# A change to a kernel

A Trainium2 kernel in Tile for eight cores. Each change is traced through the code before it is run; then its result is given, and at the end why.

## The inputs

From the reference program:

~~~python
kernel_name = 'mk_conv_seq_d4_conv_nhwc64_106bd7'
~~~

The reference program's inputs, by name, type and shape, before any split over the cores:

~~~text
x: bfloat16 [4, 64, 64, 64]
L0_conv_Wq: bfloat16 [64, 64]
L0_conv_bq: bfloat16 [64]
L0_conv_Wk: bfloat16 [64, 64]
L0_conv_bk: bfloat16 [64]
L0_conv_Wv: bfloat16 [64, 64]
L0_conv_bv: bfloat16 [64]
L0_conv_gamma: bfloat16 [1]
L1_conv_ln1_g: bfloat16 [64]
L1_conv_ln1_b: bfloat16 [64]
L1_conv_pw1_w: bfloat16 [64, 256]
L1_conv_pw1_b: bfloat16 [256]
L1_conv_dw_w: bfloat16 [3, 3, 1, 256]
L1_conv_dw_b: bfloat16 [256]
L1_conv_sca_w: bfloat16 [128, 128]
L1_conv_sca_b: bfloat16 [128]
L1_conv_pw2_w: bfloat16 [128, 64]
L1_conv_pw2_b: bfloat16 [64]
L1_conv_beta: bfloat16 [1, 1, 1, 64]
L1_conv_ln2_g: bfloat16 [64]
L1_conv_ln2_b: bfloat16 [64]
L1_conv_pw3_w: bfloat16 [64, 256]
L1_conv_pw3_b: bfloat16 [256]
L1_conv_pw4_w: bfloat16 [128, 64]
L1_conv_pw4_b: bfloat16 [64]
L1_conv_gamma: bfloat16 [1, 1, 1, 64]
L3_conv_g_W: bfloat16 [64, 32]
L3_conv_g_b: bfloat16 [32]
L3_conv_phi_W: bfloat16 [64, 32]
L3_conv_phi_b: bfloat16 [32]
L3_conv_theta_W: bfloat16 [64, 32]
L3_conv_theta_b: bfloat16 [32]
L3_conv_w_W: bfloat16 [32, 64]
L3_conv_w_b: bfloat16 [64]
L3_conv_gamma: bfloat16 [64]
L3_conv_beta: bfloat16 [64]
~~~

## The kernel

This version passes the check below. Parts that the changes do not touch are left out, as marked.

~~~python
import numpy as np
import ml_dtypes
import concourse.bass as bass
from concourse import mybir
F32 = mybir.dt.float32
BF = mybir.dt.bfloat16
AF = mybir.ActivationFunctionType
ALU = mybir.AluOpType
# ... lines 9 to 14 stand in the diff
def input_shard_spec():
    return {}
def _consts():
    bf = ml_dtypes.bfloat16
    eye = np.eye(128, dtype=np.float32)
    C = np.eye(64, dtype=np.float32) - 1.0 / 64
    I64 = np.eye(64, dtype=np.float32)
# ... lines 22 to 54 left out
def kernel(tc, ins, outs):
    nc = tc.nc
    V, S, P, T = nc.vector, nc.scalar, nc.gpsimd, nc.tensor
# ... lines 58 to 65 left out
    with ExitStack() as es:
        cp = es.enter_context(tc.sbuf_pool(name="cp", bufs=1))
        wp = es.enter_context(tc.sbuf_pool(name="wp", bufs=2))
        ep = es.enter_context(tc.sbuf_pool(name="ep", bufs=1))
        pp = es.enter_context(tc.psum_pool(name="pp", bufs=1))
# ... lines 71 to 73 left out
        Etiles = [ep.tile([128, 4096], BF, name=f"E{i}") for i in range(NE)]
        EPS = [pp.tile([128, 2, 512], F32, name=f"eps{i}") for i in range(2)]
        TPS = [pp.tile([128, 512], F32, name=f"tp{i}") for i in range(4)]
        POOLS = {"E": Etiles, "eps": EPS, "tp": TPS}
        class Slot:
# ... lines 79 to 91 left out
            def h(s, *shape):
                a = s.t.bitcast(BF)
                n = int(np.prod(shape))
                if len(shape) == 1:
                    return a[:, 0:n]
                names = "abcd"[:len(shape)]
                return a[:, 0:n].rearrange("p (%s) -> p %s" % (" ".join(names), " ".join(names)),
                                           **{c: v for c, v in zip(names, shape)})
        class Node:
# ... lines 101 to 107 stand in the diff
            n.acq, n.rel = list(acq), list(rel)
# ... lines 109 to 114 stand in the diff
        def list_schedule(t0):
            free = {k: list(range(len(v))) for k, v in POOLS.items()}
            for n in reversed(nodes):
                n.rank = getattr(n, "rank", 0.0) + n.cost
                for d in n.deps:
                    w = n.rank + (0.0 if d.eng == n.eng and d.eng in "TS" else d.lat)
                    d.rank = max(getattr(d, "rank", 0.0), w)
            for n in nodes:
                n.prio = -n.rank
# ... lines 124 to 128 left out
            for n in nodes:
                left[n.idx] = len(n.deps)
                for d in n.deps:
                    succ[d.idx].append(n)
                avail[n.idx] = max(t0, n.at)
            cand = {}
            for n in nodes:
                cand.setdefault(n.eng, [])
                eng_t[n.eng] = t0
                if not left[n.idx]:
                    cand[n.eng].append(n)
            order, t, done, pe_mode = [], t0, 0, [None]
            while done < len(nodes):
                while rel_at and rel_at[0][0] <= t + 1e-9:
                    _, k, i = rel_at.pop(0)
                    free[k].append(i)
                progress = False
                for e in cand:
# ... lines 147 to 149 left out
                    for n in cand[e]:
# ... lines 151 to 157 left out
                        key = n.prio
# ... lines 159 to 196 left out
        XL, XT, XO, QT, VB = {}, {}, {}, {}, {}
        K = {}
# ... lines 199 to 205 left out
        def ctile(name, shape, dt=BF):
            t = cp.tile(shape, dt, name=name)
            K[name] = t
            return t
# ... lines 210 to 215 left out
        cst = ctile("cst", [128, 418])
# ... lines 217 to 232 left out
        def ld(name, shape, pieces, eng=None, dt=BF):
            t = K[name] if name in K else ctile(name, shape, dt)
            for o, i in pieces(t):
                if eng is None:
                    N("P", 0.52, lambda o=o, i=i: P.dma_start(out=o, in_=i), prio=3)
                else:
                    eng.dma_start(out=o, in_=i)
            return t
        dww = ins["L1_conv_dw_w"]
        H2 = [slice(0, 64), slice(64, 128)]
        L1 = lambda k: ins["L1_conv_" + k]
        ld("w1d", [128, 256], lambda t: [(t[h, :], L1("pw1_w")[:, :]) for h in H2], nc.sync)
        ld("g1d", [128, 1], lambda t: [(t[h, :], L1("ln1_g")[:].unsqueeze(1)) for h in H2])
        ld("dwA", [128, 3, 128], lambda t: [(t[H2[i], :, :], _pb(dww[:, i, 0, 0:128], 64)) for i in range(2)], nc.sync)
        ld("dwB", [128, 3, 128], lambda t: [(t[H2[i], :, :], _pb(dww[:, i + 1, 0, 128:256], 64)) for i in range(2)], nc.sync)
        ld("dwL", [128, 3, 128], lambda t: [(t[H2[0], :, :], _pb(dww[:, 0, 0, 128:256], 64)), (t[H2[1], :, :], _pb(dww[:, 2, 0, 0:128], 64))], nc.sync)
        ld("lnb", [64, 2], lambda t: [(t[:, 0:1], L1("ln1_b")[:].unsqueeze(1)), (t[:, 1:2], L1("ln2_b")[:].unsqueeze(1))])
        ld("rows", [1, 256], lambda t: [(t[:], L1("pw1_b")[:].unsqueeze(0))])
        ld("b3c", [128, 2], lambda t: [(t[:, :], L1("pw3_b")[:].rearrange("(a p) -> p a", a=2))])
        ld("w3d", [128, 256], lambda t: [(t[h, :], L1("pw3_w")[:, :]) for h in H2], nc.sync)
        ld("g2d", [128, 1], lambda t: [(t[h, :], L1("ln2_g")[:].unsqueeze(1)) for h in H2])
        for nm, w in (("mrow", 128), ("taps", 512)):
            V.memset(ctile(nm, [128, w])[:], 0.0)
        ld("mrow", [128, 128], lambda t: [p for hh in range(2) for p in (
            (t[64 * hh:64 * hh + 9, :], dww[:, :, 0, 128 - 128 * hh:256 - 128 * hh].rearrange("a b o -> (a b) o")),
            (t[64 * hh + 9:64 * hh + 10, :], L1("dw_b")[128 - 128 * hh:256 - 128 * hh].unsqueeze(0)))], nc.sync)
# ... lines 259 to 261 left out
        ld("scb", [128, 1], lambda t: [(t[:], L1("sca_b")[:].unsqueeze(1))])
        ld("w24", [128, 2, 64], lambda t: [(t[:, 0, :], L1("pw2_w")[:, :]), (t[:, 1, :], L1("pw4_w")[:, :])], nc.sync)
        ld("bg", [128, 2, 64], lambda t: [(t[:, 0, :], _pb(L1("beta")[0, 0, 0, :], 128)), (t[:, 1, :], _pb(L1("gamma")[0, 0, 0, :], 128))], nc.sync)
        ld("b24", [128, 2, 64], lambda t: [(t[:, 0, :], _pb(L1("pw2_b")[:], 128)), (t[:, 1, :], _pb(L1("pw4_b")[:], 128))])
        ld("wl3", [128, 3, 32], lambda t: [(t[h, i, :], ins[f"L3_conv_{k}_W"][:, :]) for i, k in enumerate(("theta", "phi", "g")) for h in H2], nc.sync)
        ld("tb", [128, 1], lambda t: [(t[32 * g:32 * g + 32, :], ins["L3_conv_theta_b"][:].unsqueeze(1)) for g in range(4)])
        wwp16 = ctile("wwp16", [34, 64])
        V.memset(wwp16[:], 0.0)
# ... lines 270 to 275 stand in the diff
        xts = [ctile(f"xt{i}", [128, 32, 64]) for i in range(NB)]
        snds = [ctile("snd", [128, 33, 64])] * 2
        XHs = [ctile(f"XH{i}", [128, 9, 66]) for i in range(2)]
        atts = [ctile(f"att{i}", [128, 128]) for i in range(2)]
        agss = [ctile(f"ags{i}", [128, 264]) for i in range(2)]
        ones = ctile("ones", [1, 16])
        m2s = ctile("m2s", [64, 34], F32)
        w3p = ctile("w3p", [128, 2, 256])
        wtp = ctile("wtp", [128, 2, 128])
        wpg = ctile("wpg", [128, 2, 2, 32])
        V.memset(snds[0][64:128, 32, :], 0.0)
        for i in range(2):
            V.memset(XHs[i][:, :, 0:66:65], 0.0)
            V.memset(atts[i][:], 0.0)
            V.memset(agss[i][:], 0.0)
            V.memset(agss[i][:, 128:264].rearrange("p (k f) -> p k f", k=4)[:, :, 32:33], 1.0)
        V.memset(ones[:], 1.0)
        for t in (m2s, w3p, wtp, wpg):
            V.memset(t[:], 0.0)
        exp_n = {}
        def fold_qk():
            s1, s2 = Slot("tp"), Slot("tp")
# ... lines 298 to 301 left out
            n = N("T", 0.3, f1, acq=[s1])
            def f2():
                wqkT = ctile("wqkT", [64, 2, 2, 64])
                V.tensor_copy(out=wqkT[:], in_=s1.h(2, 64)[0:64].unsqueeze(2).to_broadcast([64, 2, 2, 64]))
            n = N("V", 0.3, f2, [n], rel=[s1])
            def f3():
                fl = K["wqkT"][:].rearrange("p i d c -> p i (d c)")
# ... lines 309 to 311 left out
            n = N("T", 0.2, f3, [n], acq=[s2])
            def f4():
                AA = ctile("AA", [128, 128])
                V.tensor_copy(out=AA[:], in_=s2.t[:, 0:128])
                for t in (wv, bv):
                    V.tensor_scalar(out=t[:], in0=t[:], scalar1=K["gam0"][:, 0:1], scalar2=None, op0=ALU.mult)
                bqk = ctile("bqk", [128, 1], F32)
                V.tensor_copy(out=bqk[:], in_=s2.t[:, 128:129])
            return N("V", 0.3, f4, [n], rel=[s2])
        def prep(b, qk, at):
            cur["prio"] = -0.3
            s = Slot("tp")
            def f():
                pt = s.h(5, 64)
                for j in range(5):
                    T.transpose(pt[:, j, :], XL[b][:, 2 * j:2 * j + 2, :].rearrange("p a c -> p (a c)"), idb[0:64, 0:64])
            n = N("T", 0.3, f, acq=[s], at=at)
            def f():
                XT[b] = xts[b]
                XO[b] = ctile(f"xo{b}", [128, 5, 64])
                V.tensor_copy(out=XO[b][:], in_=s.h(5, 64))
            n = N("V", 0.3, f, [n], rel=[s])
            def f():
                bcast(XT[b][:].rearrange("p (r a) h -> p r (a h)", r=8), XO[b][:, 0:4, :].rearrange("p a h -> p (a h)"))
# ... lines 336 to 340 left out
                def f(par=par, s=s, hs=hs):
                    pq = s.t
                    T.matmul(pq[:, 0:256], K["AA"][hs, :], XO[b][hs, 0:4, :], start=True, stop=True)
                    for i in range(2):
                        T.matmul(pq[:, 256 + 64 * i:320 + 64 * i], XO[b][hs, 2 * i:2 * i + 2, :], wv[hs, :], start=True, stop=True)
                m = N("T", 0.3, f, [n, qk], acq=[s])
                def g(par=par, s=s):
                    if par == 0:
                        QT[b] = ctile(f"qt{b}", [128, 4, 128])
                    V.tensor_scalar(out=QT[b][:, 2 * par:2 * par + 2, :], in0=s.t[:, 0:256].rearrange("p (a b) -> p a b", a=2),
                                    scalar1=K["bqk"][:, 0:1], scalar2=None, op0=ALU.add)
                m1 = N("V", 0.35, g, [m] + qn)
                def g(par=par, s=s):
                    if par == 0:
                        VB[b] = ctile(f"vb{b}", [128, 4, 64])
                    V.tensor_tensor(out=VB[b][:, 2 * par:2 * par + 2, :], in0=s.t[:, 256:384].rearrange("p (a b) -> p a b", a=2),
                                    in1=bv[:].unsqueeze(1).to_broadcast([128, 2, 64]), op=ALU.add)
# ... lines 358 to 364 left out
        def setup():
# ... lines 366 to 368 left out
            def f(dst, w, gk):
                def go():
                    t = ctile(dst, [128, 3, 128])
                    for dh in range(3):
                        V.scalar_tensor_tensor(out=t[:, dh, :], in0=w, scalar=g["g1d"][:, 0:1], in1=g[gk][:, dh, :], op0=ALU.mult, op1=ALU.mult)
                return go
# ... lines 375 to 401 left out
            def go():
                for hh in range(2):
                    V.tensor_tensor(out=g["mrow"][64 * hh:64 * hh + 9, :], in0=s.t[64 * hh:64 * hh + 9, 0:128], in1=g["mrow"][64 * hh:64 * hh + 9, :], op=ALU.mult)
                b3 = ctile("b3", [128, 2], F32)
                V.tensor_tensor(out=b3[:], in0=s.t[:, 256:258], in1=g["b3c"][:], op=ALU.add)
            out_.append(N("V", 0.6, go, [n], rel=[s]))
            def go():
                w24, bg = g["w24"], g["bg"]
                w2f = ctile("w2f", [128, 64], F32)
                V.tensor_tensor(out=w2f[:], in0=w24[:, 0, :], in1=bg[:, 0, :], op=ALU.mult)
                w2m = ctile("w2m", [128, 1], F32)
                V.tensor_reduce(out=w2m[:], in_=w2f[:], axis=AX.X, op=ALU.add)
                V.tensor_scalar(out=w2m[:], in0=w2m[:], scalar1=-1.0 / 64, scalar2=None, op0=ALU.mult)
                w2ic = ctile("w2ic", [128, 128])
                V.tensor_copy(out=w2ic[:, 0:64], in_=w2f[:])
                V.tensor_scalar(out=w2ic[:, 64:128], in0=w2f[:], scalar1=w2m[:, 0:1], scalar2=None, op0=ALU.add)
                w2b = ctile("w2b", [128, 128])
                V.tensor_scalar(out=w2b[:], in0=w2ic[:], scalar1=g["scb"][:, 0:1], scalar2=None, op0=ALU.mult)
                w4g = ctile("w4g", [128, 64])
                V.tensor_tensor(out=w4g[:], in0=w24[:, 1, :], in1=bg[:, 1, :], op=ALU.mult)
                V.tensor_scalar(out=g["scw"][:], in0=g["scw"][:], scalar1=1.0 / 4096, scalar2=None, op0=ALU.mult)
            out_.append(N("V", 1.4, go, at=AT))
            def go():
                b24, bg = g["b24"], g["bg"]
                bf_ = ctile("bf_", [128, 2, 64], F32)
                V.tensor_tensor(out=bf_[:], in0=b24[:], in1=bg[:], op=ALU.mult)
                bm = ctile("bm", [128, 1], F32)
                V.tensor_reduce(out=bm[:], in_=bf_[:, 0, :], axis=AX.X, op=ALU.add)
                V.tensor_scalar(out=bm[:], in0=bm[:], scalar1=-1.0 / 64, scalar2=None, op0=ALU.mult)
                bcen = ctile("bcen", [128, 64], F32)
                V.tensor_scalar(out=bcen[:], in0=bf_[:, 0, :], scalar1=bm[:, 0:1], scalar2=None, op0=ALU.add)
                bx2 = ctile("bx2", [128, 64], F32)
                V.tensor_tensor(out=bx2[:], in0=bf_[:, 0, :], in1=bf_[:, 1, :], op=ALU.add)
            out_.append(N("V", 1.0, go, at=AT))
            def go():
                wl3 = g["wl3"]
                for hh in range(2):
# ... lines 439 to 444 stand in the diff
            return out_
        ED, S0, AGR, TH, X4, Y1 = {}, {}, {}, {}, {}, {}
        prev = {"T": None, "S": None}
# ... lines 448 to 454 stand in the diff
                S.activation(eview(), s.t, AF.Exp, **kw())
            m = N("S", cost, f, [n, prev["S"]], rel=[s], prio=0)
            prev["S"] = m
            exp_n[key, i] = m
        def l0_exps(b, p):
            ED[b] = [Slot("E") for _ in range(4)]
            for i in range(16):
                mt, k = i // 4, i % 4
                def mm(pe, mt=mt, k=k):
                    if mt == 0 and k == 0:
                        S0[b] = wp.tile([128, 4, 4], F32, name="s4")
                    for par in range(2):
                        T.matmul(pe[:, par, :], QT[b][H2[par], mt, :], XT[b][H2[par], 8 * k:8 * k + 8, :], start=True, stop=True)
                deps = ([p["q"][0]] if mt < 2 else [p["q"][1]]) + p["tr"]
                exp_chunk((0, b), i, mm, deps, [ED[b][mt]] if k == 0 else [],
                          lambda mt=mt, k=k: ED[b][mt].t.rearrange("p (a n) -> p a n", a=2)[:, :, 512 * k:512 * k + 512],
                          lambda mt=mt, k=k: dict(accum_out=S0[b][:, mt, k:k + 1]), 1.04)
        EL = {}
        def l3_exps(b, dep):
            EL[b] = [Slot("E") for _ in range(4)]
            for i in range(16):
                r, kp = i // 2, i % 2
                def mm(pe, r=r, kp=kp):
                    for kk in range(2):
                        ks = slice(32 * (2 * kp + kk), 32 * (2 * kp + kk) + 32)
                        T.matmul(pe[:, kk, :], AGR[b][ks, r, 0:128], TH[b][ks, :], start=True, stop=True)
                exp_chunk((3, b), i, mm, dep, [EL[b][i // 4]] if i % 4 == 0 else [],
                          lambda i=i: EL[b][i // 4].t.rearrange("p (q n) -> p q n", q=4)[:, i % 4, :].rearrange("p (a n) -> p a n", a=2),
# ... lines 483 to 499 left out
        def bcast(dst, src, **kw):
            cc, sem = CC["cc"], CC["sems"].pop(0)
            inc = cc.remote_dma_broadcast_einops(dst, src, remote_sem=sem, **(kw or dict(repeat="R p f -> S p R f")))
            cc.wait_inc(sem, inc, acquire=[dst])
        def chain(eng, items, n):
            for c, f in items:
                n = N(eng, c, f, [n])
            return n
        def rsqrt(D, dst, v, n_, tag, n, mask=None):
            def a0():
                D["ri"] = wp.tile([128, n_], mybir.dt.int32, name="ri" + tag, bufs=3)
                D["rt"] = wp.tile([128, n_], F32, name="rt" + tag, bufs=3)
                D[dst] = wp.tile([128, n_], F32, name="rd" + tag, bufs=3)
# ... lines 513 to 517 left out
            for it in range(2):
                def b0():
                    V.tensor_tensor(out=D["rt"][:], in0=y(), in1=y(), op=ALU.mult)
                def b1(it=it):
                    V.scalar_tensor_tensor(out=D["rt"][:], in0=D["rt"][:], scalar=-0.5, in1=D[v][:], op0=ALU.mult, op1=ALU.mult)
                    if it == 1 and mask is not None:
                        V.tensor_tensor(out=y(), in0=y(), in1=mask[:], op=ALU.mult)
                def b2(it=it):
                    o = D[dst][:] if it == 1 else y()
                    V.scalar_tensor_tensor(out=o, in0=D["rt"][:], scalar=1.5, in1=y(), op0=ALU.add, op1=ALU.mult)
                items += [(0.075, b0), (0.075 if it < 1 or mask is None else 0.15, b1), (0.075, b2)]
            return chain("V", items, n)
        def lnorm(D, s, view, n_, out_name, n, rel, mask=None, bias=None):
            t = str(n_)
            def a():
                D["xc"] = wp.tile([128, n_, 64], BF, name="xc" + t, bufs=2)
                if bias is None:
                    V.tensor_copy(out=D["xc"][:], in_=view())
                else:
                    V.tensor_tensor(out=D["xc"][:], in0=view(), in1=K[bias][:].unsqueeze(1).to_broadcast([128, n_, 64]), op=ALU.add)
            n = N("V", 0.09 + 0.065 * n_, a, [n], rel=rel)
            def b_():
                D["sq"] = wp.tile([128, n_, 64], BF, name="sq" + t, bufs=2)
                V.tensor_tensor(out=D["sq"][:], in0=D["xc"][:], in1=D["xc"][:], op=ALU.mult)
            def c():
                D["vr"] = wp.tile([128, n_], F32, name="vr" + t, bufs=3)
                V.tensor_reduce(out=D["vr"][:], in_=D["sq"][:], axis=AX.X, op=ALU.add)
            def d():
                V.tensor_scalar(out=D["vr"][:], in0=D["vr"][:], scalar1=1.0 / 64, scalar2=1e-6, op0=ALU.mult, op1=ALU.add)
            n = chain("V", [(0.06 + 0.035 * n_, b_), (0.07 + 0.067 * n_, c), (0.075, d)], n)
            n = rsqrt(D, "rd", "vr", n_, t, n, mask)
            def e():
                D[out_name] = wp.tile([128, n_, 64], BF, name="xh" + t, bufs=2)
                V.tensor_tensor(out=D[out_name][:], in0=D["xc"][:], in1=D["rd"][:].unsqueeze(2).to_broadcast([128, n_, 64]), op=ALU.mult)
            return N("V", 0.07 + 0.067 * n_, e, [n])
        def tr2(D, src, dst, n):
            s = Slot("tp")
            def f():
                pt = s.h(2, 128)
                for p in range(2):
# ... lines 558 to 594 stand in the diff
                ov = bass.AP(bs.tensor, bs.offset, [list(bs.ap[0]), [256, 8], [1, 320]])
                bcast(rcv[:], ov, rearrange="R p S f -> S p R f")
            n = N("P", 0.3, f, evs, lat=2.0)
            def tree(w):
                def f():
                    V.tensor_tensor(out=rcv[:, 0:w, :], in0=rcv[:, 0:w, :], in1=rcv[:, w:2 * w, :], op=ALU.add)
                return f
            n = chain("V", [(0.73, tree(4)), (0.4, tree(2)), (0.23, tree(1))], n)
            def f():
                D["x1"] = wp.tile([128, 5, 64], BF, name="x1")
                V.tensor_tensor(out=D["x1"][:].rearrange("p a h -> p (a h)"), in0=rcv[:, 0, :], in1=XO[b][:].rearrange("p a h -> p (a h)"), op=ALU.add)
            n_x1 = n = N("V", 0.23, f, [n])
            s = Slot("tp")
            def f(s=s):
                xc1 = s.f(6, 64)
                for half in range(2):
                    for q in range(3):
                        T.matmul(xc1[H2[half], 2 * q:2 * q + 2, :], D["x1"][:, q + 2 * half, :], cb, start=True, stop=True)
            n = N("T", 0.3, f, [n], acq=[s], mode="c")
            n = lnorm(D, s, lambda s=s: s.f(6, 64), 6, "xh", n, [s], mask=K["msk"])
            s = Slot("tp")
            def f(s=s):
                ptr = s.h(5, 128)
                for j in range(5):
                    T.transpose(ptr[:, j, :], D["xh"][:, j:j + 2, :].rearrange("p a c -> p (a c)"), idb)
            n_tr = n = N("T", 0.3, f, [n], acq=[s])
            XH = XHs[b % 2]
            def f(s=s):
                V.tensor_copy(out=XH[:, 0:4, 1:65], in_=s.h(5, 2, 64)[:, 0:4, 0, :])
            def g(s=s):
                V.tensor_copy(out=XH[:, 4:9, 1:65], in_=s.h(5, 2, 64)[:, 0:5, 1, :])
            n = N("V", 0.3, f, [n])
            n_xh = n = N("V", 0.33, g, [n], rel=[s])
            so = [Slot("tp"), Slot("tp")]
            def conv_first():
                for o, hh in ((1, 0), (0, 1)):
                    T.matmul(so[o].f(8, 64), K["mrow"][H2[hh], :], K["taps"][H2[hh], :], start=True, stop=False)
            def conv_lone(dh):
                def f():
                    T.matmul(so[1].f(8, 64), K["wcL"][0:64, dh, :], XH[0:64, 0:8, dh:dh + 64], start=False, stop=False)
                    T.matmul(so[0].f(8, 64), K["wcL"][64:128, dh, :], XH[64:128, 1:9, dh:dh + 64], start=False, stop=False)
                return f
            def conv(o, w, off, dh):
                def f():
                    T.matmul(so[o].f(8, 64), K[w][:, dh, :], XH[:, off:off + 8, dh:dh + 64], start=False, stop=(dh == 2))
# ... lines 640 to 650 left out
            def f():
                D["y2s"] = wp.tile([128, 512], BF, name="y2s")
                V.tensor_copy(out=D["y2s"][:], in_=so[1].t)
            n1 = N("V", 0.6, f, [n1], rel=[so[1]])
            def f():
                D["Y"] = wp.tile([128, 512], BF, name="Y")
                D["ysum"] = wp.tile([128, 1], F32, name="ysum")
                V.scalar_tensor_tensor(out=D["Y"][:], in0=so[0].t, scalar=1.0, in1=D["y2s"][:], op0=ALU.mult, op1=ALU.mult, accum_out=D["ysum"][:])
            n = N("V", 0.65, f, [n0, n1], rel=[so[0]])
            def f():
                D["rm"] = RM[b]
                bcast(RM[b][:], D["ysum"][:])
            n = N("P", 0.3, f, [n], lat=1.0)
            def f():
                D["mnb"] = wp.tile([128, 1], BF, name="mnb")
                with nc.allow_low_precision("eight fp32 partial sums to one bf16 matmul operand"):
                    V.tensor_reduce(out=D["mnb"][:], in_=D["rm"][:].rearrange("p r f -> p (r f)"), axis=AX.X, op=ALU.add)
            n = N("V", 0.1, f, [n])
            sx, sp = Slot("tp"), Slot("tp")
            def f():
                T.matmul(sp.t[:, 0:1], K["scw"][:], D["mnb"][:], start=True, stop=True)
            n = N("T", 0.06, f, [n], acq=[sp, sx])
            def xa_half(half):
                def f():
                    xa = sx.f(4, 128)
                    hs = H2[half]
                    T.matmul(xa[hs, 1:3, :], D["x1"][:, 1 + 2 * half, :], ic, start=True, stop=False, skip_group_check=True)
                    T.matmul(xa[hs, 0, :], D["x1"][:, 2 * half, :], ic[:, 128:256], start=False, stop=False, skip_group_check=True)
                    T.matmul(xa[hs, 3, :], D["x1"][:, 2 + 2 * half, :], ic[:, 0:128], start=False, stop=False, skip_group_check=True)
                return f
            nxa = N("T", 0.2, xa_half(0), [n], mode="c")
            nxa = N("T", 0.2, xa_half(1), [nxa], mode="c")
            def f():
                D["w2s"] = wp.tile([128, 128], BF, name="w2s")
                V.scalar_tensor_tensor(out=D["w2s"][:], in0=K["w2ic"][:], scalar=sp.t[:, 0:1], in1=K["w2b"][:], op0=ALU.mult, op1=ALU.add)
# ... lines 686 to 692 stand in the diff
            def f():
                D["x2"] = wp.tile([128, 4, 64], F32, name="x2")
                V.tensor_tensor(out=D["x2"][:], in0=sx.f(4, 128)[:, :, 0:64], in1=K["bx2"][:].unsqueeze(1).to_broadcast([128, 4, 64]), op=ALU.add)
            n_x2 = N("V", 0.35, f, [n], rel=[sx], prio=cur["prio"] + 0.01)
            n = tr2(D, "xh2", "xt2", n)
            sz = [Slot("tp"), Slot("tp")]
            def pw3(o):
                def f():
                    osl = slice(128 * o, 128 * o + 128)
                    for w2 in range(2):
                        T.matmul(sz[o].t[:, 256 * w2:256 * w2 + 256], w3p[:, w2, osl], D["xt2"][:].rearrange("p a b -> p (a b)"),
                                 start=True, stop=True, skip_group_check=True)
                return f
            n1 = N("T", 0.29, pw3(1), [n], acq=[sz[1]])
            n0 = N("T", 0.29, pw3(0), [n1], acq=[sz[0]])
            def f():
                D["z2s"] = wp.tile([128, 512], BF, name="z2s")
                V.tensor_scalar(out=D["z2s"][:], in0=sz[1].t, scalar1=K["b3"][:, 1:2], scalar2=None, op0=ALU.add)
            n1 = N("V", 0.6, f, [n1], rel=[sz[1]])
            def f():
                D["Z"] = wp.tile([128, 512], BF, name="Z")
                V.scalar_tensor_tensor(out=D["Z"][:], in0=sz[0].t, scalar=K["b3"][:, 0:1], in1=D["z2s"][:], op0=ALU.add, op1=ALU.mult)
            n = N("V", 0.62, f, [n0, n1], rel=[sz[0]])
            s = Slot("tp")
            def f(s=s):
                pb = s.f(4, 64)
                zv = D["Z"][:].rearrange("p (w2 pr f h) -> p w2 pr f h", w2=2, pr=2, f=2)
                for half in range(2):
                    for w in range(4):
                        T.matmul(pb[H2[half], w, :], zv[:, w % 2, w // 2, half, :], K["w4g"][:], start=True, stop=True, skip_group_check=True)
            n = N("T", 0.2, f, [n], acq=[s], mode="c")
            def f(s=s):
                D["x3"] = wp.tile([128, 4, 64], BF, name="x3")
                V.tensor_tensor(out=D["x3"][:], in0=s.f(4, 64), in1=D["x2"][:], op=ALU.add)
            n_x3 = n = N("V", 0.33, f, [n, n_x2], rel=[s])
# ... lines 728 to 737 left out
            def f(s=s):
                D["gs"] = wp.tile([64, 64], F32, name="gs")
                V.tensor_copy(out=D["gs"][:], in_=s.t[0:64, 0:64])
            n = N("V", 0.13, f, [n], rel=[s])
            def f():
                D["gr"] = GR[b]
                bcast(GR[b][:], D["gs"][:])
            n = N("P", 0.3, f, [n], lat=1.3)
            def f():
                D["sc"] = wp.tile([64, 64], F32, name="sc")
                V.tensor_reduce(out=D["sc"][:], in_=D["gr"][:].rearrange("p r f -> p f r"), axis=AX.X, op=ALU.add)
            def g():
                D["nm"] = wp.tile([64, 1], F32, name="nm")
                V.tensor_reduce(out=D["nm"][:], in_=D["sc"][:], axis=AX.X, op=ALU.max, negate=True)
            n = chain("V", [(0.6, f), (0.13, g)], n)
            def f():
                D["ea"] = wp.tile([64, 64], F32, name="ea")
                D["sa"] = wp.tile([64, 1], F32, name="sa")
                S.activation(D["ea"][:], D["sc"][:], AF.Exp, bias=D["nm"][:, 0:1], accum_out=D["sa"][:])
            n = N("S", 0.35, f, [n], prio=-2)
            def f():
                D["ra"] = wp.tile([64, 1], F32, name="ra")
                V.reciprocal(out=D["ra"][:], in_=D["sa"][:])
            def g():
                D["at"] = wp.tile([64, 2, 64], BF, name="at")
                V.tensor_scalar(out=D["at"][:], in0=D["ea"][:].unsqueeze(1).to_broadcast([64, 2, 64]), scalar1=D["ra"][:, 0:1], scalar2=None, op0=ALU.mult)
            n = chain("V", [(0.075, f), (0.15, g)], n)
            s = Slot("tp")
            def f(s=s):
                T.transpose(s.h(64), D["at"][:].rearrange("p a b -> p (a b)"), idb[0:64, 0:64])
            n = N("T", 0.1, f, [n], acq=[s])
            bd = atts[b % 2]
            def f(s=s):
                for h in H2:
                    V.tensor_copy(out=bd[h, h], in_=s.h(64)[h, :])
            n = N("V", 0.2, f, [n], rel=[s])
            s = Slot("tp")
            def f(s=s):
                T.matmul(s.f(256), bd[:], D["x3"][:].rearrange("p a b -> p (a b)"), start=True, stop=True)
            n = N("T", 0.17, f, [n], acq=[s])
            def f(s=s):
                X4[b] = D["x4"] = cp.tile([128, 4, 64], BF, name=f"x4_{b}")
                V.tensor_tensor(out=D["x4"][:], in0=s.f(4, 64), in1=D["x3"][:], op=ALU.add)
            n_x4 = n = N("V", 0.33, f, [n], rel=[s])
            n = tr2(D, "x4", "xt4", n)
            s1, s2 = Slot("tp"), Slot("tp")
            def f():
                xt4 = D["xt4"]
                ppg = s2.t
                for k in range(4):
                    T.matmul(ppg[:, 128 + 32 * k:160 + 32 * k], xt4[:, k % 2, :], wpg[:, k // 2, 1, :], start=True, stop=True, skip_group_check=True)
                for k in range(4):
                    T.matmul(ppg[32 * k:32 * k + 32, 0:128], wpg[:, k // 2, 0, :], xt4[:, k % 2, :], start=True, stop=True, skip_group_check=True)
            n = N("T", 0.5, f, [n], acq=[s2])
            def f():
                for w2 in range(2):
                    T.matmul(s1.t[:, 256 * w2:256 * w2 + 256], wtp[:, w2, :], D["xt4"][:].rearrange("p a b -> p (a b)"), start=True, stop=True, skip_group_check=True)
            n1 = N("T", 0.3, f, [n], acq=[s1])
            def f():
                ags = agss[b % 2]
                ppg = s2.t
                V.tensor_copy(out=ags[:, 0:128], in_=ppg[:, 0:128])
                V.tensor_copy(out=ags[:, 128:264].rearrange("p (k f) -> p k f", k=4)[:, :, 0:32], in_=ppg[:, 128:256].rearrange("p (k f) -> p k f", k=4))
            n = N("V", 0.38, f, [n], rel=[s2])
            def f():
                AGR[b] = AG[b]
                bcast(AG[b][:], agss[b % 2][:])
            n = N("P", 0.3, f, [n], lat=1.8)
            def f():
                TH[b] = wp.tile([128, 512], BF, name="th")
                V.tensor_scalar(out=TH[b][:], in0=s1.t, scalar1=K["tb"][:, 0:1], scalar2=None, op0=ALU.add)
            n1 = N("V", 0.6, f, [n1], rel=[s1])
            return [n, n1], n_x4
        def u3(b):
# ... lines 812 to 830 stand in the diff
            def g():
                D["y1"] = wp.tile([128, 4, 34], BF, name="y1")
                V.tensor_tensor(out=D["y1"][:], in0=sn.f(4, 34), in1=D["rs"][:].unsqueeze(2).to_broadcast([128, 4, 34]), op=ALU.mult)
            n = N("V", 0.08, f, [n])
            n_y = n = N("V", 0.23, g, [n], rel=[sn])
            s = Slot("tp")
            def f(s=s):
                for nt in range(4):
                    T.matmul(s.t[0:34, 0:34], D["y1"][:, nt, :], D["y1"][:, nt, :], start=(nt == 0), stop=(nt == 3))
            n = N("T", 0.2, f, [n], acq=[s])
            def f(s=s):
                V.tensor_tensor(out=m2s[0:34, :], in0=s.t[0:34, 0:34], in1=m2s[0:34, :], op=ALU.add)
            n_m = N("V", 0.1, f, [n], rel=[s])
            s = Slot("tp")
            def f(s=s):
                for nt in range(4):
                    T.transpose(s.h(4, 128)[0:34, nt, :], D["y1"][:, nt, :], idb)
            n = N("T", 0.35, f, [n_y], acq=[s], prio=cur["prio"] + 0.05)
            def f(s=s):
                Y1[b] = cp.tile([34, 4, 128], BF, name=f"yt{b}")
                V.tensor_copy(out=Y1[b][:], in_=s.h(4, 128)[0:34])
            n = N("V", 0.4, f, [n], rel=[s], prio=cur["prio"] + 0.05)
            return n_m, n
        def final(ms_nodes, yt_nodes, x4_nodes):
            cur["prio"] = 8
            D = {}
            wwp, gb = K["wwp16"], K["gb"]
            def f():
                D["mr"] = MR
                bcast(MR[:], m2s[:])
                open_final()
            n = N("P", 0.3, f, ms_nodes, lat=1.0)
            def f():
                D["ms"] = wp.tile([34, 34], F32, name="ms")
                V.tensor_reduce(out=D["ms"][:], in_=D["mr"][0:34].rearrange("p r f -> p f r"), axis=AX.X, op=ALU.add)
            n = N("V", 0.35, f, [n])
            s = Slot("tp")
            def f(s=s):
                T.matmul(s.t[0:34, 0:64], D["ms"][:], K["wwp"][:], start=True, stop=True)
            n = N("T", 0.3, f, [n], acq=[s])
            def f(s=s):
                D["tt"] = wp.tile([34, 2, 64], F32, name="tt")
                V.tensor_copy(out=D["tt"][:, 0, :], in_=s.t[0:34, 0:64])
                V.tensor_tensor(out=D["tt"][:, 1, :], in0=s.t[0:34, 0:64], in1=K["wwp"][:], op=ALU.mult)
            n = N("V", 0.25, f, [n], rel=[s])
            s = Slot("tp")
            def f(s=s):
                p2_ = s.f(2, 64)[0:34]
                T.matmul(p2_[:, 0, :], K["s34t"][:, 1, :], D["tt"][:, 0, :], start=True, stop=True)
                T.matmul(p2_[:, 1, :], K["s34t"][:, 0, :], D["tt"][:, 1, :], start=True, stop=True)
            n = N("T", 0.4, f, [n], acq=[s])
            def f(s=s):
                p2_ = s.f(2, 64)[0:34]
                st = wp.tile([34, 2, 64], F32, name="stt")
# ... lines 885 to 893 left out
            def f():
                D["sd"] = wp.tile([34, 64], F32, name="sdt")
                S.activation(D["sd"][:], D["vv"][:], AF.Sqrt)
            n = N("S", 1.6, f, [n])
            def f():
                st, sd = D["st"], D["sd"]
# ... lines 900 to 910 left out
            for b in range(NB):
                s = Slot("tp")
                def f(b=b, s=s):
                    pf = s.f(4, 64)
                    for nt in range(4):
                        w = (nt % 2) * 2 + nt // 2
                        T.matmul(pf[:, w, :], Y1[b][:, nt, :], D["wsc"][:], start=True, stop=True, skip_group_check=True)
                n = N("T", 0.25, f, [n0, yt_nodes[b]], acq=[s])
                def f(b=b, s=s):
                    D["ob", b] = cp.tile([128, 256], BF, name=f"ob{b}")
                    V.tensor_tensor(out=D["ob", b][:].rearrange("p (a c) -> p a c", a=4), in0=s.f(4, 64), in1=X4[b][:], op=ALU.add)
                n = N("V", 0.35, f, [n, x4_nodes[b]], rel=[s])
                def f(b=b):
                    of = RCV[b][:, :, 0:256]
                    bcast(of, D["ob", b][:])
                    for half in range(2):
                        dst = out[b].rearrange("h (r f w) c -> f h r (w c)", r=8, f=2)
# ... lines 928 to 931 left out
        after = []
# ... lines 933 to 966 left out
~~~

## The check

Each version is built for the chip and then run in the instruction-level simulator with its race detector on. The run must end, and the outputs must be finite and agree with the reference within bounds. A version can fail by a data race, a semaphore race, a deadlock, NaN or inf, wrong values, a read of memory that it has not written, or a refusal by the build. The simulator fills memory that was never written with NaN and refuses most reads of bytes that still belong to an earlier tile. Tile gives a tile its slot at its first write; tiles of one tag take their slots in the order in which the code first writes them, while other ready work may be reordered; a deadlock over slots is found when the kernel is built.

## Change 1, to the kernel above

~~~diff
--- before.py
+++ after.py
@@ -9,6 +9,8 @@
 AX = mybir.AxisListType
 G8 = [list(range(8))]
 NB = 4
+AVG = [((0, 1), (2, 3))] * 4
+UM = (0, 1, 2)
 UG = 2
 SWP, URG = 2.0, 0.7
 DBG = True
@@ -101,7 +103,7 @@
             pass
         nodes = []
         cur = {"prio": 0}
-        def N(eng, cost, fn, deps=(), acq=(), rel=(), prio=None, lat=None, mode="f", at=0.0):
+        def N(eng, cost, fn, deps=(), acq=(), rel=(), prio=None, lat=None, mode="f", at=0.0, cnt=None):
             n = Node()
             n.eng, n.cost, n.fn = eng, cost, fn
             n.deps = [d for d in deps if d is not None]
@@ -109,6 +111,7 @@
             n.prio = cur["prio"] if prio is None else prio
             n.lat = lat if lat is not None else {"V": 0.13, "T": 0.17, "S": 0.17, "P": 0.15, "D": 2.0}[eng]
             n.mode, n.at, n.is_exp = mode, at, False
+            n.cnt = cnt if cnt is not None else n.cost * 1950.0
             n.idx = len(nodes)
             nodes.append(n)
             return n
@@ -270,6 +273,7 @@
         nc.sync.dma_start(out=wwp16[0:32, :], in_=ins["L3_conv_w_W"][:, :])
         ld("gb", [34, 2, 64], lambda t: [(t[:, 0, :], _pb(ins["L3_conv_gamma"][:], 34)), (t[:, 1, :], _pb(ins["L3_conv_beta"][:], 34))])
         ld("s34t", [34, 2, 34], lambda t: [(t[:], s34_d[:, :, :])], dt=F32)
+        p2f = ctile("p2f", [128, 34], F32)
         wrm = ctile("wrm", [128, 1], F32)
         V.memset(wrm[:], 0.0)
         S.activation(wrm[:], wrm[:], AF.Exp)
@@ -439,6 +443,7 @@
                     hs = H2[hh]
                     V.tensor_copy(out=wtp[hs, hh, :].rearrange("p (g d) -> p g d", g=4), in_=wl3[hs, 0, :].unsqueeze(1).to_broadcast([64, 4, 32]))
                     V.tensor_copy(out=wpg[hs, hh, :, :], in_=wl3[hs, 1:3, :])
+                V.tensor_copy(out=p2f[:], in_=cst[:, 384:418])
                 wwp = ctile("wwp", [34, 64], F32)
                 V.tensor_copy(out=wwp[:], in_=wwp16[:])
             out_.append(N("V", 0.8, go, at=AT))
@@ -448,7 +453,7 @@
         bank = {}
         def exp_chunk(key, i, mm, deps, eslot, eview, kw, cost):
             s = Slot("eps")
-            n = N("T", 0.27, lambda: mm(s.t), [prev["T"]] + deps, acq=[s] + eslot, prio=0, mode=("r", "q")[key[0] // 3])
+            n = N("T", 0.27, lambda: mm(s.t), [prev["T"]] + deps, acq=[s] + eslot, prio=0, mode=("r", "q")[key[0] // 3], cnt=(512, 256)[key[0] // 3])
             prev["T"] = n
             n.is_exp = True
             def f():
@@ -558,37 +563,53 @@
                     T.transpose(pt[:, p, :], D[src][:, 2 * p:2 * p + 2, :].rearrange("p a c -> p (a c)"), idb)
             n = N("T", 0.2, f, [n], acq=[s])
             def g():
-                D[dst] = wp.tile([128, 2, 128], BF, name="tro", bufs=4)
+                D[dst] = wp.tile([128, 2, 128], BF, name="tro", bufs=3)
                 V.tensor_copy(out=D[dst][:], in_=s.h(2, 128))
             return N("V", 0.2, g, [n], rel=[s])
         def mid(b, p, setup_nodes):
             cur["prio"] = -1 + 0.1 * b
             D = {}
             snd = snds[b % 2]
-            def f():
-                D["st"] = wp.tile([128, 4], F32, name="st")
-                V.tensor_reduce(out=D["st"][:], in_=S0[b][:], axis=AX.X, op=ALU.add)
-            def g():
-                D["rs"] = wp.tile([128, 4], F32, name="rs")
-                V.reciprocal(out=D["rs"][:], in_=D["st"][:])
-            def h():
-                D["vs"] = wp.tile([128, 4, 64], BF, name="vs")
-                V.tensor_tensor(out=D["vs"][:], in0=VB[b][:], in1=D["rs"][:].unsqueeze(2).to_broadcast([128, 4, 64]), op=ALU.mult)
-            n = N("V", 0.09, f, [exp_n[(0, b), 15], p["v"]])
-            n_vs = chain("V", [(0.09, g), (0.34, h)], n)
+            groups = AVG[b]
+            n_vs, first = [None] * 4, [None] * 4
             evs = []
-            for k in range(4):
-                s = Slot("tp")
-                for mt in range(4):
-                    def f(k=k, s=s, mt=mt):
-                        for par in range(2):
-                            T.matmul(s.t[H2[par], :], D["vs"][:, mt, :], ED[b][mt].t[:, 2048 * par + 512 * k:2048 * par + 512 * k + 512], start=(mt == 0), stop=(mt == 3))
-                    n = N("T", 0.265, f, [n if mt else n_vs], acq=[s] if mt == 0 else [], rel=[ED[b][mt]] if k == 3 else [], mode="c", prio=0.02 + 0.1 * b)
-                def g(k=k, s=s):
-                    V.tensor_copy(out=snd[:, 8 * k:8 * k + 8, :], in_=s.f(8, 64))
-                    if k == 0:
-                        V.tensor_copy(out=snd[0:64, 32, :], in_=snd[0:64, 0, :])
-                evs.append(N("V", 0.62, g, [n], rel=[s]))
+            for gi, g in enumerate(groups):
+                gs = slice(g[0], g[-1] + 1)
+                ng = len(g)
+                def f(gi=gi, gs=gs):
+                    if gi == 0:
+                        D["st"] = wp.tile([128, 4], F32, name="st")
+                        D["rs"] = wp.tile([128, 4], F32, name="rs")
+                        D["vs"] = wp.tile([128, 4, 64], BF, name="vs")
+                    V.tensor_reduce(out=D["st"][:, gs], in_=S0[b][:, gs, :], axis=AX.X, op=ALU.add)
+                def fr(gs=gs):
+                    V.reciprocal(out=D["rs"][:, gs], in_=D["st"][:, gs])
+                def fv(gs=gs, ng=ng):
+                    V.tensor_tensor(out=D["vs"][:, gs, :], in0=VB[b][:, gs, :], in1=D["rs"][:, gs].unsqueeze(2).to_broadcast([128, ng, 64]), op=ALU.mult)
+                n = N("V", 0.09, f, [exp_n[(0, b), 4 * g[-1] + 3], p["v"]])
+                nv = chain("V", [(0.09, fr), (0.08 + 0.067 * ng, fv)], n)
+                for k in range(4):
+                    s = Slot("tp")
+                    n = nv if k == 0 else n_last
+                    for mt in g:
+                        def f(k=k, s=s, mt=mt, g=g):
+                            for par in range(2):
+                                T.matmul(s.t[H2[par], :], D["vs"][:, mt, :], ED[b][mt].t[:, 2048 * par + 512 * k:2048 * par + 512 * k + 512], start=(mt == g[0]), stop=(mt == g[-1]))
+                        n = N("T", 0.265, f, [n], acq=[s] if mt == g[0] else [], rel=[ED[b][mt]] if k == 3 else [], mode="c", cnt=1024)
+                    n_last = n
+                    def f(k=k, s=s, gi=gi):
+                        if gi == 0 and len(groups) > 1:
+                            V.tensor_copy(out=snd[:, 8 * k:8 * k + 8, :], in_=s.f(8, 64))
+                            return
+                        if gi:
+                            V.tensor_tensor(out=snd[:, 8 * k:8 * k + 8, :], in0=s.f(8, 64), in1=snd[:, 8 * k:8 * k + 8, :], op=ALU.add)
+                        else:
+                            V.tensor_copy(out=snd[:, 8 * k:8 * k + 8, :], in_=s.f(8, 64))
+                        if k == 0:
+                            V.tensor_copy(out=snd[0:64, 32, :], in_=snd[0:64, 0, :])
+                    n = N("V", 0.62, f, [n, first[k]], rel=[s])
+                    first[k] = n
+            evs = first
             rcv = RCV[b]
             def f():
                 bs = snd[:]
@@ -686,7 +707,7 @@
             n = N("V", 0.2, f, [n], rel=[sp])
             def f():
                 for w in range(8):
-                    T.matmul(sx.f(4, 128)[H2[w // 4], w % 4, :], D["Y"][:, 64 * w:64 * w + 64], D["w2s"][:], start=False, stop=(w in (3, 7)), skip_group_check=True)
+                    T.matmul(sx.f(4, 128)[H2[w // 4], w % 4, :], D["Y"][:, 64 * w:64 * w + 64], D["w2s"][:], start=False, stop=True, skip_group_check=True)
             n = N("T", 0.35, f, [n, nxa], mode="c")
             n = lnorm(D, sx, lambda: sx.f(4, 128)[:, :, 64:128], 4, "xh2", n, [], bias="bcen")
             ln_copy = n
@@ -812,19 +833,42 @@
             cur["prio"] = 6 + 0.1 * b
             sn = Slot("tp")
             D = {}
-            for i in range(0, 16, UG):
-                def f(i0=i):
-                    pn = sn.f(4, 34)
-                    for i in range(i0, i0 + UG):
+            if b in UM:
+                sm = Slot("tp")
+                for i in range(16):
+                    def f(i=i):
                         r, kp = i // 2, i % 2
                         ev = EL[b][i // 4].t.rearrange("p (q n) -> p q n", q=4)[:, i % 4, :].rearrange("p (a n) -> p a n", a=2)
                         for kk in range(2):
                             k = 2 * kp + kk
-                            for nt in range(4):
-                                T.matmul(pn[:, nt, :], ev[:, kk, 128 * nt:128 * nt + 128], AGR[b][:, r, 128 + 34 * k:162 + 34 * k],
-                                         start=(i == 0 and kk == 0 and nt == 0), stop=(i == 15 and kk == 1), skip_group_check=True)
-                n = N("T", 0.28 * UG, f, [exp_n[(3, b), i + UG - 1]] + ([n] if i else []), acq=[sn] if i == 0 else [],
-                      rel=[EL[b][i // 4]] if (i + UG) % 4 == 0 else [])
+                            T.matmul(sm.t[64 * kk:64 * kk + 34, :], AGR[b][:, r, 128 + 34 * k:162 + 34 * k], ev[:, kk, :], start=(i == 0), stop=(i == 15))
+                    n = N("T", 0.27, f, [exp_n[(3, b), i]] + ([n] if i else []), acq=[sm] if i == 0 else [],
+                          rel=[EL[b][i // 4]] if i % 4 == 3 else [], mode="c", cnt=1024)
+                def f():
+                    D["ut"] = wp.tile([98, 512], F32, name="ut", bufs=1)
+                    for kk in range(2):
+                        V.tensor_copy(out=D["ut"][64 * kk:64 * kk + 34, :], in_=sm.t[64 * kk:64 * kk + 34, :])
+                n = N("V", 1.2, f, [n], rel=[sm])
+                def f():
+                    for nt in range(4):
+                        for kk in range(2):
+                            T.matmul(sn.f(4, 34)[:, nt, :], D["ut"][64 * kk:64 * kk + 34, 128 * nt:128 * nt + 128], K["p2f"][64 * kk:64 * kk + 34, :],
+                                     start=(kk == 0), stop=(kk == 1), skip_group_check=True)
+                n = N("T", 1.0, f, [n], acq=[sn])
+            else:
+                for i in range(0, 16, UG):
+                    def f(i0=i):
+                        pn = sn.f(4, 34)
+                        for i in range(i0, i0 + UG):
+                            r, kp = i // 2, i % 2
+                            ev = EL[b][i // 4].t.rearrange("p (q n) -> p q n", q=4)[:, i % 4, :].rearrange("p (a n) -> p a n", a=2)
+                            for kk in range(2):
+                                k = 2 * kp + kk
+                                for nt in range(4):
+                                    T.matmul(pn[:, nt, :], ev[:, kk, 128 * nt:128 * nt + 128], AGR[b][:, r, 128 + 34 * k:162 + 34 * k],
+                                             start=(i == 0 and kk == 0 and nt == 0), stop=(i == 15 and kk == 1), skip_group_check=True)
+                    n = N("T", 0.28 * UG, f, [exp_n[(3, b), i + UG - 1]] + ([n] if i else []), acq=[sn] if i == 0 else [],
+                          rel=[EL[b][i // 4]] if (i + UG) % 4 == 0 else [])
             def f():
                 D["rs"] = wp.tile([128, 4], F32, name="rsu")
                 V.reciprocal(out=D["rs"][:], in_=sn.f(4, 34)[:, :, 32])
~~~

### Trace

**Step 1, hunks in order.**
- `AVG` splits mt into (0,1),(2,3) for every b; `UM = (0, 1, 2)`.
- `N` gains `cnt`, stored as `n.cnt`; `exp_chunk` passes it.
- New tile `p2f` [128, 34] F32, filled in a setup node from `cst[:, 384:418]`.
- `tr2`: tag `tro` goes from 4 bufs to 3.
- `mid`: statistics, `vs` and the AV product run in two groups; the second group adds into `snd`.
- The `w2s` matmuls get `stop=True` for all eight w.
- `u3` for b in 0..2: transposed product into a tp bank `sm`, rows 0:34 and 64:98; copy to `ut` [98, 512] F32; matmuls through `p2f` into `sn`. For b = 3 the old loop remains.

**Step 2, `cnt`.** No printed line reads it, and the default `n.cost * 1950.0` is plain Python. Nothing on the chip changes by it.

**Step 3, `p2f`.** `cst` is already `[128, 418]`, so 384:418 is in bounds. Who writes `p2f` before `u3`? The setup node that also writes `wtp` and `wpg`. `AGR` comes from matmuls that read `wpg`, and `u3` waits on `exp_n[(3, b), i]`, which comes after `AGR`. The fill therefore precedes the read. The values of those 34 columns are in left-out lines.

**Step 4, `tro` at 3.** Are four alive at once? In the printed lines each `mid` has `xt2` and later `xt4`, and `xt2` is finished with after `pw3`, long before `xt4`. One per b is alive, so four would need all four `mid` chains to hold one at once. The staggered priorities and exp chain make that remote.

**Step 5, grouped AV.** Group 0, k=0: mt=0 has start True and stop False, mt=1 has start False and stop True; then `tensor_copy` writes `snd[:, 0:8]` and returns. Group 1, k=0: mt=2 starts, mt=3 stops, the add reads one PSUM operand and one SBUF operand, and row 32 is copied from the summed row 0. For k=3, `rel=[ED[b][mt]]` frees mt 0 and 1 in group 0, mt 2 and 3 in group 1, once each. The defaults `g=g`, `gs=gs`, `gi=gi` bind the loop values. `first[k]` orders each add after its copy, and `evs = first` ends with the group 1 nodes, so the broadcast waits for full sums. The two halves of a matmul write partitions 0:64 and 64:128, which are column tiles and different quadrants.

**Step 6, tile creation in group 0.** Can group 1 run its `f` before `D["st"]` exists? Group 0 waits on chunk 7, group 1 on chunk 15. Eight exps of about 1.04 lie between, so the list scheduler meets group 0 first, with a higher rank.

**Step 7, single `snd`.** Group 0 of b+1 can now write `snd` after its chunk 7 rather than 15. Batch b needs about 2.1 of PE time plus copies after its own chunk 15, and roughly 8 passes before b+1's chunk 7. The broadcast of b should be emitted first. The margin is smaller, but still there.

**Step 8, `stop=True`.** The Trainium skill's page "PSUM — Partial Sum Buffer" says that `last_mm` behaves as flag 0. `start` stays False, so the sums are unchanged.

**Step 9, `sm`.** At i=0, kk=0 writes `sm.t[0:34, :]` (quadrants 0 and 1), and kk=1 writes `sm.t[64:98, :]` (quadrants 2 and 3), both with start. The clears are per bank and quadrant and do not meet. At i=7, r=3, kp=1, k is 2 and 3, and columns 196:230 and 230:264 lie inside 264. i=15 stops both. K is 128 for both, so these are column tiles of full height; different column tiles may write one bank on disjoint partitions. 512 fp32 columns fill exactly one bank.

**Step 10, `ut`.** Both copies start on quadrant boundaries and cover rows 0:34 and 64:98. Rows 34:64 stay unwritten; do later reads touch them? They take only `64 * kk:64 * kk + 34`. No NaN enters. `rel=[sm]` is on this copy and `sn` is acquired afterwards, so no extra tp slot is held across the wait. `bufs=1` serializes b, and its readers are the very next T node.

**Step 11, the matmuls into `sn`.** `T.matmul(sn.f(4, 34)[:, nt, :], D["ut"][64 * kk:64 * kk + 34, ...], K["p2f"][64 * kk:64 * kk + 34, :], start=(kk == 0), stop=(kk == 1))`. For nt=0: kk=0 reads partitions 0:34, so it sits in row groups 0 and 1 of the array; kk=1 reads 64:98, row groups 2 and 3. Both write the same 128 partitions and the same columns 0:34 of one tp bank. Flags are sound: nt=1's start clears bits only, after nt=0's pair is issued.

Does anything make kk=1 wait for kk=0? Both are in one `f`, back to back on the tensor queue, with no other engine between. Queue order alone is not enough: "PSUM — Partial Sum Buffer" states that different row tiles may not access one bank at the same time, and that two TensorE writes from different row tiles of one tiling mode into one bank and quadrant raise the collision error or give wrong sums. The scheduler supplies only queue order for two TensorE instructions, with row tiles named as the exception. "TensorE: Matmul & The Clock Gate" has matmuls of distinct row groups starting about 4 ns apart, so the overlap is real. The pattern repeats for nt=1..3, where kk=1 of one nt is also followed by kk=0 of the next in the other row tile.

**Step 12, contrast with the old code.** `l0_exps` puts `H2[par]` into `pe[:, par, :]`, separate banks; `l3_exps` uses `pe[:, kk, :]`; `conv_first` and `conv_lone` send rows 0:64 to `so[1]` and rows 64:128 to `so[0]`. No printed line of those sends two partial row tiles into one bank, so the new pattern is a departure.

**Step 13, weighing.** The grouped AV, the `sm` accumulation and `ut` close. The fault left is the `sn` pair, met for b=0 on every schedule, since its matmuls are adjacent by construction. The forecast is a PSUM bank conflict between unordered writes of row tiles 0 and 64. The remaining doubt is whether the race detector models row-tile concurrency for these fp32 matmuls; if it does not, the values come out right.

Verdict before the run: it fails with a data race (chance of passing: 36 in 100).

### Result

The version failed with a data race.

~~~text
concourse.bass_interp.WorkerRaceCondition: Worker process crashed during simulation: 1 (exit code 1), 2 (exit code 1), 3 (exit code 1), 4 (exit code 1), 5 (exit code 1), 7 (exit code 1), 8 (exit code 1)
Worker 1 raised bass_rust.PsumBankConflict: PSUM bank conflict (core 0): PE WRITE(tp1_123) and the earlier PE WRITE(tp1_123) both use PSUM bank 5, partitions 0-31, and nothing orders them: the earlier instruction is PE instruction #1417 and engine PE is only synchronized with PE instructions through #1392. PSUM collision: two Tensor Engine matmuls from different row tiles (stationary operands at SBUF partitions 0 and 64, tiling mode 64x128) write the same PSUM bank quadrant (partitions 0-127 and 0-127) without ordering. The PE array runs different row tiles of one tiling mode concurrently; on  [cut]
Prior Instruction I-1638 :  PE Matmult out=[dt.float32@tp1_123_set:[[512, 128], [1, 34]]] in=[dt.float32@p2f_210_set:[[34, 34], [1, 34]], dt.float32@ut_1394_set:[[512, 34], [1, 128]]] start_tensor_calc=True stop_tensor_calc=False tile_size=(64, 128) tile_position=(0, 0)  layer=timed_kernel
Current Instruction I-1639 :  PE Matmult out=[dt.float32@tp1_123_set:[[512, 128], [1, 34]]] in=[dt.float32@p2f_210_set+2176:[[34, 34], [1, 34]], dt.float32@ut_1394_set+32768:[[512, 34], [1, 128]]] start_tensor_calc=False stop_tensor_calc=True tile_size=(64, 128) tile_position=(64, 0)  layer=timed_kernel
Prior Instruction Traceback:
File "kernel.py", line 1009, in kernel
n.fn()
File "kernel.py", line 855, in f
T.matmul(sn.f(4, 34)[:, nt, :], D["ut"][64 * kk:64 * kk + 34, 128 * nt:128 * nt + 128], K["p2f"][64 * kk:64 * kk + 34, :],
~~~

## Trying a fix

Step 11 found it: I-1638 and I-1639 are its kk=0 and kk=1 matmuls for tp1_123, bank 5, row tiles 0 and 64; the message is cut after "concurrently; on". One K=98 matmul supplies the sum without two row tiles, provided `ut` rows 34:64 hold zeros.

~~~diff
--- before.py
+++ after.py
@@ -847,4 +847,5 @@
                 def f():
                     D["ut"] = wp.tile([98, 512], F32, name="ut", bufs=1)
+                    V.memset(D["ut"][32:64, :], 0.0)
                     for kk in range(2):
                         V.tensor_copy(out=D["ut"][64 * kk:64 * kk + 34, :], in_=sm.t[64 * kk:64 * kk + 34, :])
@@ -852,7 +853,6 @@
                 def f():
                     for nt in range(4):
-                        for kk in range(2):
-                            T.matmul(sn.f(4, 34)[:, nt, :], D["ut"][64 * kk:64 * kk + 34, 128 * nt:128 * nt + 128], K["p2f"][64 * kk:64 * kk + 34, :],
-                                     start=(kk == 0), stop=(kk == 1), skip_group_check=True)
+                        T.matmul(sn.f(4, 34)[:, nt, :], D["ut"][:, 128 * nt:128 * nt + 128], K["p2f"][0:98, :],
+                                 start=True, stop=True, skip_group_check=True)
                 n = N("T", 1.0, f, [n], acq=[sn])
             else:
~~~

Each nt now has one matmul over 98 partitions, so no second row tile meets it in the bank. The memset covers partitions 32:64 before the copy rewrites 32 and 33, so rows 34:64 are finite zeros and add nothing while `p2f` is finite. Tile sizes and slot counts stay. The remaining risks are the left-out values in `cst[:, 384:418]` and a fault in the single `snd` or `tro` ordering that the conflict hid. Chance of passing: 85 in 100.

The patched version passed the check.

The run confirms that one matmul over 98 partitions closes the conflict, and that rows 34:64 of `p2f`, filled from left-out values, are finite, since the outputs are. The patched version was not run on a chip. The patch cures the fault: one row tile is left. It gives up only the split into two half-height matmuls and adds a memset per batch of `UM`. No hunk was tested alone.

## Why change 1 failed

The deciding rule stands on the Trainium skill's page "PSUM — Partial Sum Buffer": matmuls from different row tiles of one tiling mode may not write one bank and quadrant together, and queue order does not separate them. Before the change, the loop over `UG` took `ev` and `AGR[b]` at full height, so every matmul into `sn` used the same row tile. A chip would be harmed: that page measured error 1004 for such pairs at four or more fp32 columns, and here there are 34.

The trace in hindsight. The forecast was right, by the right cause. Step 11 decided it, and Step 12's contrast with `l0_exps`, `l3_exps` and `conv_lone` holds in the printed lines. The result settles Step 13's doubt: the detector does model row-tile concurrency for these fp32 matmuls. Step 3 rested on left-out lines for the values in `cst[:, 384:418]`. Step 4's "remote", Step 6's order of the two groups and Step 7's margin are guesses about the schedule, since much of the code that orders the nodes is left out. The patched version keeps all three; its pass shows no failure from them in the simulator.

To carry over. When matmuls of one tiling mode use different row tiles, because their operands start at different SBUF partitions such as 0 and 64, and write one PSUM bank and quadrant, check for more than queue order between them. This holds whether they accumulate into the same columns or write separate ones. Correct start and stop flags do not order row tiles.
